# A change to a kernel

A Trainium2 kernel in Tile for eight cores. Each change is traced through the code before it is run; then its result is given, and at the end why.

## The inputs

From the reference program:

~~~python
kernel_name = 'mk_vit_tower_d1_tok_img1024_r4_af52ec'
~~~

The reference program's inputs, by name, type and shape, before any split over the cores:

~~~text
x: bfloat16 [16, 3, 96, 96]
L0_tok_W: bfloat16 [256, 768]
L0_tok_b: bfloat16 [256]
L0_tok_cls_token: bfloat16 [1, 1, 256]
L0_tok_pos_embed: bfloat16 [1, 37, 256]
L0_attn_W_Q: bfloat16 [16, 64, 256]
L0_attn_W_K: bfloat16 [16, 64, 256]
L0_attn_W_V: bfloat16 [16, 64, 256]
L0_attn_W_O: bfloat16 [16, 256, 64]
L0_attn_b_Q: bfloat16 [16, 64]
L0_attn_b_K: bfloat16 [16, 64]
L0_attn_b_V: bfloat16 [16, 64]
L0_attn_b_O: bfloat16 [256]
L0_ffn_W1: bfloat16 [1024, 256]
L0_ffn_b1: bfloat16 [1024]
L0_ffn_W2: bfloat16 [256, 1024]
L0_ffn_b2: bfloat16 [256]
~~~

## The kernel

This version passes the check below.

~~~python
import numpy as np
import ml_dtypes
import concourse.bass as bass
import concourse.tile as tile
from concourse import mybir
from concourse.libnrt import (
    PhysicalAddress,
    get_dma_mask_from_physical,
    logical_to_physical_core_id,
)
F32 = mybir.dt.float32
BF16 = mybir.dt.bfloat16
ALU = mybir.AluOpType
ACTF = mybir.ActivationFunctionType
AX = mybir.AxisListType
NEG = -1.0e30
LN_EPS = 1e-5
Q_EPS = 1e-5
def input_shard_spec():
    return {"x": (("core_a", "core_b", "hbm"), None, None, None)}
def _consts():
    c = np.zeros((128, 680), np.float32)
    c[:, 0:128] = np.eye(128)
    c[0:64, 128:192] = 1.0
    c[64:128, 192:256] = 1.0
    for img in range(2):
        for r in range(37):
            c[r, 256 + 64 * img + r] = 1.0
        c[37, 256 + 64 * img : 256 + 64 * img + 36] = 1.0
        c[38, 256 + 64 * img + 36] = 1.0
    pos = np.array([r + 1 for r in range(36)] + [0])
    m = np.where(pos[None, :] > pos[:, None], NEG, 0.0)
    for h in range(8):
        c[0:37, 384 + 37 * h : 384 + 37 * (h + 1)] = m
    return c
def kernel(tc, ins, outs):
    nc = tc.nc
    out = outs[0]
    x = ins["x"]
    PE = mybir.EngineType.PE
    ctab = nc.inline_tensor(_consts().astype(ml_dtypes.bfloat16), name="ctab")
    from contextlib import ExitStack
    with ExitStack() as st:
        sb = st.enter_context(tc.sbuf_pool(name="sb", bufs=1))
        psH = st.enter_context(tc.psum_pool(name="psH", bufs=1))
        psS = st.enter_context(tc.psum_pool(name="psS", bufs=1))
        psW = st.enter_context(tc.psum_pool(name="psW", bufs=5))
        nc.scalar.preload_act_table_set("natural_log_exp_and_others")
        cst = sb.tile([128, 680], BF16, name="cst")
        nc.scalar.dma_start(out=cst[:], in_=ctab[:, :])
        ident = cst[:, 0:128]
        bones = cst[:, 128:256]
        esel = cst[0:39, 256:384]
        mask = cst[0:37, 384:680]
        wt_nat = sb.tile([128, 2, 768], BF16, name="wt_nat")
        nc.sync.dma_start(out=wt_nat[:], in_=ins["L0_tok_W"][:, :].rearrange("(a p) d -> p a d", p=128))
        x2 = sb.tile([128, 36, 96], BF16, name="x2")
        xv = x[:, :, :, :].rearrange("b c (ph py) w -> py (b c ph) w", py=16)
        for s in range(8):
            eng = (nc.scalar, nc.gpsimd)[s % 2]
            n = 96 - 2 * s
            eng.dma_start(out=x2[s : 128 : 8, :, 0:n], in_=xv[:, :, 2 * s : 96])
        posb = sb.tile([39, 256], BF16, name="posb")
        pe_ = ins["L0_tok_pos_embed"]
        nc.gpsimd.dma_start(out=posb[0:36, :], in_=pe_[0, 1:37, :])
        nc.gpsimd.dma_start(out=posb[36:37, :], in_=pe_[0, 0:1, :])
        nc.gpsimd.dma_start(out=posb[37:38, :], in_=ins["L0_tok_b"][:].unsqueeze(0))
        nc.gpsimd.dma_start(out=posb[38:39, :], in_=ins["L0_tok_cls_token"][0, 0:1, :])
        rows = sb.tile([1, 4, 1024], BF16, name="rows")
        nc.gpsimd.dma_start(out=rows[:, 0, :], in_=ins["L0_attn_b_Q"][:, :].flatten().unsqueeze(0))
        nc.gpsimd.dma_start(out=rows[:, 1, :], in_=ins["L0_attn_b_K"][:, :].flatten().unsqueeze(0))
        nc.gpsimd.dma_start(out=rows[:, 2, :], in_=ins["L0_attn_b_V"][:, :].flatten().unsqueeze(0))
        nc.gpsimd.dma_start(out=rows[:, 3, :], in_=ins["L0_ffn_b1"][:].unsqueeze(0))
        orow = sb.tile([1, 2, 256], BF16, name="orow")
        nc.gpsimd.dma_start(out=orow[:, 0, :], in_=ins["L0_attn_b_O"][:].unsqueeze(0))
        nc.gpsimd.dma_start(out=orow[:, 1, :], in_=ins["L0_ffn_b2"][:].unsqueeze(0))
        wo_nat = sb.tile([128, 2, 16, 64], BF16, name="wo_nat")
        for a in range(2):
            nc.scalar.dma_start(
                out=wo_nat[:, a], in_=ins["L0_attn_W_O"][:, a * 128 : (a + 1) * 128, :].rearrange("i d h -> d i h")
            )
        wT = {}
        for nm in ("Q", "K", "V"):
            wT[nm] = sb.tile([128, 2, 1024], BF16, name=f"w{nm}T")
            nc.sync.dma_start_transpose(out=wT[nm][:], in_=ins[f"L0_attn_W_{nm}"][:, :, :].rearrange("i h m -> (i h) m"))
        w1T = sb.tile([128, 2, 1024], BF16, name="w1T")
        nc.sync.dma_start_transpose(out=w1T[:], in_=ins["L0_ffn_W1"][:, :])
        w2T = sb.tile([128, 8, 256], BF16, name="w2T")
        nc.sync.dma_start_transpose(out=w2T[:], in_=ins["L0_ffn_W2"][:, :])
        ones = sb.tile([128, 128], BF16, name="ones")
        nc.gpsimd.memset(ones[:], 1.0)
        onesf = sb.tile([128, 128], F32, name="onesf")
        nc.gpsimd.memset(onesf[:], 1.0)
        vblk = sb.tile([128, 2, 8, 128], BF16, name="vblk")
        nc.gpsimd.memset(vblk[:], 0.0)
        amat = sb.tile([128, 8, 2, 64], BF16, name="amat")
        nc.gpsimd.memset(amat[:], 0.0)
        zT = sb.tile([128, 8, 2, 64], BF16, name="zT")
        nc.gpsimd.memset(zT[:], 0.0)
        h1T = sb.tile([128, 8, 2, 64], BF16, name="h1T")
        nc.gpsimd.memset(h1T[:], 0.0)
        dummy = sb.tile([128, 1], F32, name="dummy")
        epst = sb.tile([128, 1], F32, name="epst")
        nc.vector.memset(epst[:], LN_EPS)
        gath = sb.tile([128, 8, 256], BF16, name="gath")
        nc.vector.memset(gath[:], 0.0)
        wtT = sb.tile([128, 6, 256], BF16, name="wtT")
        for a in range(2):
            pt = psW.tile([128, 6, 128], BF16, name="pw")
            wv = wt_nat[:, a, :].rearrange("p (c ps j) -> p c j ps", c=3, j=2)
            for cj in range(6):
                nc.tensor.transpose(pt[:, cj, :], wv[:, cj // 2, cj % 2, :], ident)
            (nc.vector.tensor_copy if a == 0 else nc.scalar.copy)(
                out=wtT[:, :, a * 128 : (a + 1) * 128], in_=pt[:]
            )
        H = psH.tile([128, 256], F32, name="H")
        mm = nc.tensor.matmul
        mm(H[:], lhsT=esel, rhs=posb[:], start=True, stop=False, skip_group_check=True)
        for cj in range(6):
            for b in range(2):
                xs = x2[:, b * 18 + (cj // 2) * 6 : b * 18 + (cj // 2) * 6 + 6, :].rearrange(
                    "p ph (pw px) -> p (ph pw) px", px=16
                )[:, :, cj % 2]
                mm(H[64 * b : 64 * b + 36, :], lhsT=xs, rhs=wtT[:, cj, :], start=False, stop=True, skip_group_check=True)
        def layernorm_T(tag):
            stt = sb.tile([128, 6], F32, name=f"st{tag}")
            nc.vector.bn_stats(out=stt[:], in_=H[:])
            mv = sb.tile([128, 2], F32, name=f"mv{tag}")
            nc.vector.bn_aggr(out=mv[:], in_=stt[:])
            rstd = sb.tile([128, 1], F32, name=f"rs{tag}")
            nc.scalar.activation(rstd[:], mv[:, 1:2], ACTF.Ln, bias=epst[:])
            nc.scalar.activation(rstd[:], rstd[:], ACTF.Exp, scale=-0.5)
            xn = sb.tile([128, 256], BF16, name=f"xn{tag}")
            nc.vector.tensor_scalar(
                out=xn[:], in0=H[:], scalar1=mv[:, 0:1], scalar2=rstd[:], op0=ALU.subtract, op1=ALU.mult
            )
            pt = psW.tile([128, 2, 128], BF16, name="pw")
            for k in range(2):
                nc.tensor.transpose(pt[:, k, :], xn[:, k * 128 : (k + 1) * 128], ident)
            xnT = sb.tile([128, 2, 2, 64], BF16, name=f"xnT{tag}")
            nc.vector.tensor_copy(out=xnT[:].rearrange("p k b t -> p k (b t)"), in_=pt[:])
            return xnT
        xnT = layernorm_T("a")
        qk = {}
        for n, nm in enumerate(("Q", "K")):
            qk[nm] = sb.tile([128, 8, 2, 37], BF16, name=f"{nm}T")
            for g in range(2):
                pt = psW.tile([128, 4, 2, 37], F32, name="pw")
                for c in range(4):
                    cc = g * 4 + c
                    sl = slice(cc * 128, (cc + 1) * 128)
                    mm(pt[:, c], lhsT=rows[:, n, sl], rhs=ones[0:1, 0:74], start=True, stop=False)
                    for k in range(2):
                        mm(pt[:, c], lhsT=wT[nm][:, k, sl], rhs=xnT[:, k, :, 0:37], start=False, stop=k == 1)
                (nc.vector.tensor_copy if g == 0 else nc.scalar.copy)(out=qk[nm][:, g * 4 : g * 4 + 4], in_=pt[:])
        S = []
        for par in range(2):
            s = psS.tile([128, 8, 37], F32, name=f"S{par}")
            mm(s[:].rearrange("p c q -> p (c q)"), lhsT=esel[0:37, :], rhs=mask, start=True, stop=False, skip_group_check=True)
            S.append(s)
        for c in range(8):
            for par in range(2):
                ps = slice(64 * par, 64 * par + 64)
                for b in range(2):
                    mm(
                        S[par][64 * b : 64 * b + 37, c, :], lhsT=qk["Q"][ps, c, b, :], rhs=qk["K"][ps, c, b, :],
                        start=False, stop=True, skip_group_check=True,
                    )
        for b in range(2):
            pt = psW.tile([128, 8, 64], F32, name="pw")
            for par in range(2):
                ps = slice(64 * par, 64 * par + 64)
                bv = rows[:, 2, :].rearrange("o (c r h) -> o r c h", r=2, h=64)[:, par]
                mm(pt[ps], lhsT=ones[0:1, 0:64], rhs=bv, start=True, stop=False, skip_group_check=True)
                for k in range(2):
                    wv = wT["V"][:, k, :].rearrange("p (c r h) -> p r c h", r=2, h=64)[:, par]
                    mm(pt[ps], lhsT=xnT[:, k, b, :], rhs=wv, start=False, stop=k == 1, skip_group_check=True)
            for par in range(2):
                ps = slice(64 * par, 64 * par + 64)
                (nc.vector.tensor_copy if par == 0 else nc.scalar.copy)(
                    out=vblk[ps, b, :, 64 * par : 64 * par + 64], in_=pt[ps]
                )
        woT = sb.tile([128, 8, 256], BF16, name="woT")
        for a in range(2):
            pt = psW.tile([128, 8, 128], BF16, name="pw")
            for c in range(8):
                nc.tensor.transpose(pt[:, c, :], wo_nat[:, a, 2 * c : 2 * c + 2, :].rearrange("p i h -> p (i h)"), ident)
            (nc.vector.tensor_copy if a == 0 else nc.scalar.copy)(out=woT[:, :, a * 128 : (a + 1) * 128], in_=pt[:])
        q1 = sb.tile([128, 2, 1024], BF16, name="q1")
        q2 = sb.tile([128, 8, 256], BF16, name="q2")
        for i, (w, q) in enumerate(((w1T, q1), (w2T, q2))):
            wf = w[:].rearrange("p a b -> p (a b)")
            qf = q[:].rearrange("p a b -> p (a b)")
            asum = sb.tile([128, 1], F32, name=f"as{i}")
            scr = sb.tile([128, 2048], BF16, name=f"scr{i}")
            nc.scalar.activation(scr[:], wf, ACTF.Abs, accum_out=asum[:])
            tot = psW.tile([128, 1], F32, name="pw")
            mm(tot[:], lhsT=onesf[:], rhs=asum[:], start=True, stop=True)
            thr = sb.tile([128, 2], F32, name=f"thr{i}")
            nc.vector.tensor_scalar(out=thr[:, 0:1], in0=tot[:], scalar1=0.5 / 262144.0, scalar2=0.5 * Q_EPS, op0=ALU.mult, op1=ALU.add)
            nc.vector.tensor_scalar(out=thr[:, 1:2], in0=tot[:], scalar1=-0.5 / 262144.0, scalar2=-0.5 * Q_EPS, op0=ALU.mult, op1=ALU.add)
            lo = sb.tile([128, 2048], BF16, name=f"lo{i}")
            nc.vector.tensor_scalar(out=lo[:], in0=wf, scalar1=thr[:, 1:2], scalar2=None, op0=ALU.is_lt)
            nc.vector.scalar_tensor_tensor(out=qf, in0=wf, scalar=thr[:, 0:1], in1=lo[:], op0=ALU.is_gt, op1=ALU.subtract)
        for par in range(2):
            mx = sb.tile([128, 8], F32, name=f"mx{par}")
            nc.vector.tensor_reduce(out=mx[:], in_=S[par][:], axis=AX.X, op=ALU.max)
            sd = sb.tile([128, 8, 37], F32, name=f"sd{par}")
            nc.vector.tensor_tensor(
                out=sd[:], in0=S[par][:], in1=mx[:].unsqueeze(2).broadcast_to([128, 8, 37]), op=ALU.subtract
            )
            nc.scalar.activation(amat[:, :, par, 0:37], sd[:], ACTF.Exp, scale=0.125)
        pt = psW.tile([128, 8, 2, 64], BF16, name="pw")
        for c in range(8):
            nc.tensor.transpose(
                pt[:, c].rearrange("p b t -> p (b t)"), amat[:, c].rearrange("p r q -> p (r q)"), ident
            )
        AT = sb.tile([128, 8, 2, 37], BF16, name="AT")
        nc.vector.tensor_copy(out=AT[:, 0:4], in_=pt[:, 0:4, :, 0:37])
        nc.scalar.copy(out=AT[:, 4:8], in_=pt[:, 4:8, :, 0:37])
        for g in range(2):
            cs = slice(g * 4, g * 4 + 4)
            den = psW.tile([128, 4, 2, 37], F32, name="pw")
            mm(den[:].rearrange("p c b t -> p (c b t)"), lhsT=bones, rhs=AT[:, cs].rearrange("p c b t -> p (c b t)"), start=True, stop=True)
            zp = psW.tile([128, 4, 2, 37], F32, name="pw")
            for c in range(4):
                for b in range(2):
                    mm(zp[:, c, b, :], lhsT=vblk[:, b, g * 4 + c, :], rhs=AT[:, g * 4 + c, b, :], start=True, stop=True)
            rden = sb.tile([128, 4, 2, 37], F32, name=f"rden{g}")
            nc.vector.reciprocal(out=rden[:], in_=den[:])
            nc.vector.tensor_tensor(out=zT[:, cs, :, 0:37], in0=zp[:], in1=rden[:], op=ALU.mult)
        mm(H[:], lhsT=ones[0:1, :], rhs=orow[:, 0, :], start=False, stop=True, skip_group_check=True)
        for c in range(8):
            mm(H[:], lhsT=zT[:, c].rearrange("p b t -> p (b t)"), rhs=woT[:, c, :], start=False, stop=True, skip_group_check=True)
        xnT2 = layernorm_T("b")
        for g in range(2):
            pt = psW.tile([128, 4, 2, 37], F32, name="pw")
            for c in range(4):
                cc = g * 4 + c
                sl = slice(cc * 128, (cc + 1) * 128)
                mm(pt[:, c], lhsT=rows[:, 3, sl], rhs=ones[0:1, 0:74], start=True, stop=False)
                for k in range(2):
                    mm(pt[:, c], lhsT=q1[:, k, sl], rhs=xnT2[:, k, :, 0:37], start=False, stop=k == 1)
            dst = h1T[:, g * 4 : g * 4 + 4, :, 0:37]
            if g == 0:
                nc.vector.tensor_scalar(out=dst, in0=pt[:], scalar1=0.0, scalar2=None, op0=ALU.max)
            else:
                nc.scalar.activation(dst, pt[:], ACTF.Relu)
        mm(H[:], lhsT=ones[0:1, :], rhs=orow[:, 1, :], start=False, stop=True, skip_group_check=True)
        for c in range(8):
            mm(H[:], lhsT=h1T[:, c].rearrange("p b t -> p (b t)"), rhs=q2[:, c, :], start=False, stop=True, skip_group_check=True)
        fin = sb.tile([128, 256], BF16, name="fin")
        nc.vector.tensor_copy(out=fin[:], in_=H[:])
        with tc.collective(replica_groups=[list(range(8))], shared_outs=[gath[:]], sems=1) as cc:
            (recv,) = cc.sems
            for arm in tc.SwitchCoreId([mybir.EngineType.Pool]):
                rank = arm.logical % 8
                dst = logical_to_physical_core_id(arm.logical - rank, arm.node_id_4, trn_type="TRN2")
                pa = PhysicalAddress.from_phys(dst)
                mask_e = get_dma_mask_from_physical(arm.pa.phys, dst)
                cc.remote_dma(
                    out_ap=gath[:, rank, :], in_ap=fin[:], remote_sem=recv, local_sem=None,
                    pid=pa.pnc, routing_id=pa.rid, dma_engine_mask=mask_e,
                )
                if rank == 0:
                    total = 0
                    for r in range(8):
                        src = logical_to_physical_core_id(arm.logical + r, arm.node_id_4, trn_type="TRN2")
                        total += bin(get_dma_mask_from_physical(src, dst)).count("1")
                    cc.wait_inc(recv, total, acquire=[gath[:]])
        for b in range(2):
            eng = nc.sync if b == 0 else nc.scalar
            ov = out.rearrange("(r b) t e -> b t r e", b=2)
            eng.dma_start(out=ov[b, 1:37], in_=gath[64 * b : 64 * b + 36])
            eng.dma_start(out=ov[b, 0:1], in_=gath[64 * b + 36 : 64 * b + 37])
~~~

## The check

Each version is built for the chip and then run in the instruction-level simulator with its race detector on. The run must end, and the outputs must be finite and agree with the reference within bounds. A version can fail by a data race, a semaphore race, a deadlock, NaN or inf, wrong values, a read of memory that it has not written, or a refusal by the build. The simulator fills memory that was never written with NaN and refuses most reads of bytes that still belong to an earlier tile. Tile gives a tile its slot at its first write; tiles of one tag take their slots in the order in which the code first writes them, while other ready work may be reordered; a deadlock over slots is found when the kernel is built. The race detector takes semaphore waits and drains, with what follows from them, as order. Queue order serves between TensorE's matmuls and transposes, except in the row-tile case below; on another engine it does not order a compute instruction's write after an earlier compute instruction's read, whatever the distance. It also counts as data races, when nothing orders them, two engines on one PSUM bank and 32-partition quadrant, reads included; two matmuls from different row tiles of one tiling mode into one bank and quadrant; and two Pool instructions in which different Q7 cores both read or both write the same 16 partitions, the cores being counted from each operand's start partition. A wait on an engine's compute instruction covers its earlier compute instructions. Most reads of SBUF or PSUM bytes last written under another tensor's name are refused, padding included.

## Change 1, to the kernel above

~~~diff
--- before.py
+++ after.py
@@ -10,248 +10,365 @@
 )
 F32 = mybir.dt.float32
 BF16 = mybir.dt.bfloat16
+U16 = mybir.dt.uint16
 ALU = mybir.AluOpType
 ACTF = mybir.ActivationFunctionType
 AX = mybir.AxisListType
 NEG = -1.0e30
 LN_EPS = 1e-5
 Q_EPS = 1e-5
+T = 37
+R = 74
+MAGIC = 192.0
 def input_shard_spec():
     return {"x": (("core_a", "core_b", "hbm"), None, None, None)}
 def _consts():
-    c = np.zeros((128, 680), np.float32)
-    c[:, 0:128] = np.eye(128)
-    c[0:64, 128:192] = 1.0
-    c[64:128, 192:256] = 1.0
-    for img in range(2):
-        for r in range(37):
-            c[r, 256 + 64 * img + r] = 1.0
-        c[37, 256 + 64 * img : 256 + 64 * img + 36] = 1.0
-        c[38, 256 + 64 * img + 36] = 1.0
-    pos = np.array([r + 1 for r in range(36)] + [0])
-    m = np.where(pos[None, :] > pos[:, None], NEG, 0.0)
-    for h in range(8):
-        c[0:37, 384 + 37 * h : 384 + 37 * (h + 1)] = m
-    return c
+    a = np.zeros((128, 202), np.float32)
+    a[:, 0:128] = np.eye(128)
+    for b in range(2):
+        for t in range(T):
+            m = 128 + b * T + t
+            a[t, m] = 1.0
+            a[37 if t else 38, m] = 1.0
+    c = np.zeros((128, 293), np.float32)
+    c[0:64, 0:64] = 1.0
+    c[64:128, 64:128] = 1.0
+    for b in range(2):
+        c[np.arange(T), 128 + 64 * b + np.arange(T)] = 1.0
+    c[0:T, 256:293] = np.where(np.arange(T)[None, :] > np.arange(T)[:, None], NEG, 0.0)
+    return a, c
 def kernel(tc, ins, outs):
     nc = tc.nc
     out = outs[0]
     x = ins["x"]
-    PE = mybir.EngineType.PE
-    ctab = nc.inline_tensor(_consts().astype(ml_dtypes.bfloat16), name="ctab")
+    E = mybir.EngineType
+    ca, cb = _consts()
+    ctab_a = nc.inline_tensor(ca.astype(ml_dtypes.bfloat16), name="ctab_a")
+    ctab_b = nc.inline_tensor(cb.astype(ml_dtypes.bfloat16), name="ctab_b")
     from contextlib import ExitStack
     with ExitStack() as st:
         sb = st.enter_context(tc.sbuf_pool(name="sb", bufs=1))
         psH = st.enter_context(tc.psum_pool(name="psH", bufs=1))
-        psS = st.enter_context(tc.psum_pool(name="psS", bufs=1))
-        psW = st.enter_context(tc.psum_pool(name="psW", bufs=5))
+        psS = st.enter_context(tc.psum_pool(name="psS", bufs=2))
+        psW = st.enter_context(tc.psum_pool(name="psW", bufs=3))
+        st.enter_context(tc.manual_schedule(engines={E.PE, E.DVE, E.Activation, E.Pool, E.SP}))
+        mm = nc.tensor.matmul
+        vec, act, pool = nc.vector, nc.scalar, nc.gpsimd
+        def wbank(shape, dt, name="pw"):
+            return psW.tile(shape, dt, name=name)
+        dum = sb.tile([128, 512], BF16, name="dum")
+        vec.memset(dum[:], 0.0)
+        posb = sb.tile([128, 256], BF16, name="posb")
+        vec.memset(posb[:], 0.0)
+        brow = sb.tile([128, 128], BF16, name="brow")
+        vec.memset(brow[:], 0.0)
+        x2 = sb.tile([128, 1184], BF16, name="x2")
+        vec.memset(x2[32:64, :], 0.0)
+        for b in range(2):
+            vec.memset(x2[0:32, b * 592 : b * 592 + 16], 0.0)
+        wt_nat = sb.tile([128, 1792], BF16, name="wt_nat")
+        vec.memset(wt_nat[:, 1536:1792], 0.0)
+        epst = sb.tile([128, 1], F32, name="epst")
+        vec.memset(epst[:], LN_EPS)
+        cst = sb.tile([128, 202], BF16, name="cst")
+        act.dma_start(out=cst[:], in_=ctab_a[:, :])
+        ident = cst[:, 0:128]
+        esel = cst[:, 128:202]
+        for a in range(2):
+            nc.sync.dma_start(
+                out=wt_nat[:, a * 768 : a * 768 + 768], in_=ins["L0_tok_W"][a * 128 : a * 128 + 128, :]
+            )
+        def load_x(eng, b, c):
+            eng.dma_start(
+                out=x2[16 * c : 16 * c + 16, b * 592 + 16 : b * 592 + 592].rearrange("p (h w) -> p h w", w=96),
+                in_=x[b, c, :, :].rearrange("(ph py) w -> py ph w", py=16),
+            )
+        load_x(act, 0, 0)
+        load_x(act, 1, 0)
+        load_x(act, 0, 1)
+        load_x(pool, 1, 1)
+        load_x(pool, 0, 2)
+        load_x(pool, 1, 2)
         nc.scalar.preload_act_table_set("natural_log_exp_and_others")
-        cst = sb.tile([128, 680], BF16, name="cst")
-        nc.scalar.dma_start(out=cst[:], in_=ctab[:, :])
-        ident = cst[:, 0:128]
-        bones = cst[:, 128:256]
-        esel = cst[0:39, 256:384]
-        mask = cst[0:37, 384:680]
-        wt_nat = sb.tile([128, 2, 768], BF16, name="wt_nat")
-        nc.sync.dma_start(out=wt_nat[:], in_=ins["L0_tok_W"][:, :].rearrange("(a p) d -> p a d", p=128))
-        x2 = sb.tile([128, 36, 96], BF16, name="x2")
-        xv = x[:, :, :, :].rearrange("b c (ph py) w -> py (b c ph) w", py=16)
-        for s in range(8):
-            eng = (nc.scalar, nc.gpsimd)[s % 2]
-            n = 96 - 2 * s
-            eng.dma_start(out=x2[s : 128 : 8, :, 0:n], in_=xv[:, :, 2 * s : 96])
-        posb = sb.tile([39, 256], BF16, name="posb")
-        pe_ = ins["L0_tok_pos_embed"]
-        nc.gpsimd.dma_start(out=posb[0:36, :], in_=pe_[0, 1:37, :])
-        nc.gpsimd.dma_start(out=posb[36:37, :], in_=pe_[0, 0:1, :])
-        nc.gpsimd.dma_start(out=posb[37:38, :], in_=ins["L0_tok_b"][:].unsqueeze(0))
-        nc.gpsimd.dma_start(out=posb[38:39, :], in_=ins["L0_tok_cls_token"][0, 0:1, :])
-        rows = sb.tile([1, 4, 1024], BF16, name="rows")
-        nc.gpsimd.dma_start(out=rows[:, 0, :], in_=ins["L0_attn_b_Q"][:, :].flatten().unsqueeze(0))
-        nc.gpsimd.dma_start(out=rows[:, 1, :], in_=ins["L0_attn_b_K"][:, :].flatten().unsqueeze(0))
-        nc.gpsimd.dma_start(out=rows[:, 2, :], in_=ins["L0_attn_b_V"][:, :].flatten().unsqueeze(0))
-        nc.gpsimd.dma_start(out=rows[:, 3, :], in_=ins["L0_ffn_b1"][:].unsqueeze(0))
-        orow = sb.tile([1, 2, 256], BF16, name="orow")
-        nc.gpsimd.dma_start(out=orow[:, 0, :], in_=ins["L0_attn_b_O"][:].unsqueeze(0))
-        nc.gpsimd.dma_start(out=orow[:, 1, :], in_=ins["L0_ffn_b2"][:].unsqueeze(0))
-        wo_nat = sb.tile([128, 2, 16, 64], BF16, name="wo_nat")
+        wnat = {}
+        for nm in ("Q", "K", "V"):
+            wnat[nm] = sb.tile([128, 8, 256], BF16, name=f"w{nm}n")
+        w1n = sb.tile([128, 8, 256], BF16, name="w1n")
+        w2n = sb.tile([128, 2, 1024], BF16, name="w2n")
+        wo_n = sb.tile([128, 2, 16, 64], BF16, name="wo_n")
+        wo_p = sb.tile([128, 16, 2, 64], BF16, name="wo_p")
+        def load_w(nm):
+            nc.sync.dma_start(
+                out=wnat[nm][:], in_=ins[f"L0_attn_W_{nm}"][:, :, :].rearrange("i h m -> (i h) m").rearrange("(c p) m -> p c m", p=128)
+            )
+        load_w("Q")
+        load_w("K")
+        pool.dma_start(out=posb[0:37, :], in_=ins["L0_tok_pos_embed"][0, :, :])
+        pool.dma_start(out=posb[37:38, :], in_=ins["L0_tok_b"][:].unsqueeze(0))
+        pool.dma_start(out=posb[38:39, :], in_=ins["L0_tok_cls_token"][0, 0:1, :])
+        bq_v = lambda nm: ins[f"L0_attn_b_{nm}"][:, :].flatten().rearrange("(c p) -> c p", p=128)
+        pool.dma_start(out=brow[0:8, :], in_=bq_v("Q"))
+        pool.dma_start(out=brow[8:16, :], in_=bq_v("K"))
+        cst2 = sb.tile([128, 293], BF16, name="cst2")
+        pool.dma_start(out=cst2[:], in_=ctab_b[:, :])
+        bones = cst2[:, 0:128]
+        msel = cst2[:, 128:256]
+        mask = cst2[:, 256:293]
+        pool.dma_start(out=brow[16:24, :], in_=bq_v("V"))
+        pool.dma_start(out=brow[24:32, :], in_=ins["L0_ffn_b1"][:].rearrange("(c p) -> c p", p=128))
+        pool.dma_start(out=posb[39:40, :], in_=ins["L0_attn_b_O"][:].unsqueeze(0))
+        pool.dma_start(out=posb[40:41, :], in_=ins["L0_ffn_b2"][:].unsqueeze(0))
+        pool.memset(wnat["V"][0:1, 0, 0:2], 0.0)
+        load_w("V")
+        nc.sync.dma_start(out=w1n[:], in_=ins["L0_ffn_W1"][:, :].rearrange("(c p) m -> p c m", p=128))
+        for r in range(2):
+            nc.sync.dma_start(
+                out=wo_n[:, r].rearrange("p l h -> p (l h)"),
+                in_=ins["L0_attn_W_O"][:, :, :].rearrange("(c r) (g l) h -> r c g (l h)", r=2, l=16)[r],
+            )
+        nc.sync.dma_start(out=w2n[:], in_=ins["L0_ffn_W2"][:, :].rearrange("(a p) f -> p a f", p=128))
+        amat = sb.tile([128, 8, 2, 64], BF16, name="amat")
+        pool.memset(amat[:], 0.0)
+        vblk = sb.tile([128, 2, 8, 128], BF16, name="vblk")
+        pool.memset(vblk[:], 0.0)
+        ones = sb.tile([128, 128], BF16, name="ones")
+        pool.memset(ones[:], 1.0)
+        gath = sb.tile([128, 8, 256], BF16, name="gath")
+        pool.memset(gath[0:R], 0.0)
+        for h in range(2):
+            pool.tensor_copy(out=wo_p[:, 8 * h : 8 * h + 8], in_=wo_n[:, :, 8 * h : 8 * h + 8].rearrange("p r l h -> p l r h"))
+        pd = wbank([128, 512], F32)
+        for _ in range(8):
+            mm(pd[:], lhsT=dum[:, 0:128], rhs=dum[:], start=True, stop=True, skip_group_check=True)
+        wtT = sb.tile([128, 8, 256], BF16, name="wtT")
         for a in range(2):
-            nc.scalar.dma_start(
-                out=wo_nat[:, a], in_=ins["L0_attn_W_O"][:, a * 128 : (a + 1) * 128, :].rearrange("i d h -> d i h")
-            )
+            pt = wbank([128, 8, 128], BF16)
+            for px in range(16):
+                o = 64 * (px % 2)
+                o0 = a * 768 + px
+                nc.tensor.transpose(pt[o : o + 64, px // 2, :], wt_nat[:, o0 : o0 + 1009 : 16], ident)
+            es = slice(a * 128, a * 128 + 128)
+            vec.tensor_copy(out=wtT[:, 0:5, es], in_=pt[:, 0:5])
+            act.copy(out=wtT[:, 5:8, es], in_=pt[:, 5:8])
+            if a == 0:
+                vec.tensor_copy(out=x2[64:128, 0:1183], in_=x2[0:64, 1:1184])
+        H = psH.tile([128, 256], F32, name="H")
+        Hr = H[0:R, :]
+        mm(Hr, lhsT=esel, rhs=posb[:], start=True, stop=False, skip_group_check=True)
+        for a in range(2):
+            for k in range(8):
+                mm(
+                    H[0:R, a * 128 : a * 128 + 128], lhsT=x2[:, 2 * k : 2 * k + 1169 : 16],
+                    rhs=wtT[:, k, a * 128 : a * 128 + 128], start=False, stop=True, skip_group_check=True,
+                )
         wT = {}
-        for nm in ("Q", "K", "V"):
-            wT[nm] = sb.tile([128, 2, 1024], BF16, name=f"w{nm}T")
-            nc.sync.dma_start_transpose(out=wT[nm][:], in_=ins[f"L0_attn_W_{nm}"][:, :, :].rearrange("i h m -> (i h) m"))
-        w1T = sb.tile([128, 2, 1024], BF16, name="w1T")
-        nc.sync.dma_start_transpose(out=w1T[:], in_=ins["L0_ffn_W1"][:, :])
-        w2T = sb.tile([128, 8, 256], BF16, name="w2T")
-        nc.sync.dma_start_transpose(out=w2T[:], in_=ins["L0_ffn_W2"][:, :])
-        ones = sb.tile([128, 128], BF16, name="ones")
-        nc.gpsimd.memset(ones[:], 1.0)
-        onesf = sb.tile([128, 128], F32, name="onesf")
-        nc.gpsimd.memset(onesf[:], 1.0)
-        vblk = sb.tile([128, 2, 8, 128], BF16, name="vblk")
-        nc.gpsimd.memset(vblk[:], 0.0)
-        amat = sb.tile([128, 8, 2, 64], BF16, name="amat")
-        nc.gpsimd.memset(amat[:], 0.0)
-        zT = sb.tile([128, 8, 2, 64], BF16, name="zT")
-        nc.gpsimd.memset(zT[:], 0.0)
-        h1T = sb.tile([128, 8, 2, 64], BF16, name="h1T")
-        nc.gpsimd.memset(h1T[:], 0.0)
-        dummy = sb.tile([128, 1], F32, name="dummy")
-        epst = sb.tile([128, 1], F32, name="epst")
-        nc.vector.memset(epst[:], LN_EPS)
-        gath = sb.tile([128, 8, 256], BF16, name="gath")
-        nc.vector.memset(gath[:], 0.0)
-        wtT = sb.tile([128, 6, 256], BF16, name="wtT")
-        for a in range(2):
-            pt = psW.tile([128, 6, 128], BF16, name="pw")
-            wv = wt_nat[:, a, :].rearrange("p (c ps j) -> p c j ps", c=3, j=2)
-            for cj in range(6):
-                nc.tensor.transpose(pt[:, cj, :], wv[:, cj // 2, cj % 2, :], ident)
-            (nc.vector.tensor_copy if a == 0 else nc.scalar.copy)(
-                out=wtT[:, :, a * 128 : (a + 1) * 128], in_=pt[:]
-            )
-        H = psH.tile([128, 256], F32, name="H")
-        mm = nc.tensor.matmul
-        mm(H[:], lhsT=esel, rhs=posb[:], start=True, stop=False, skip_group_check=True)
-        for cj in range(6):
-            for b in range(2):
-                xs = x2[:, b * 18 + (cj // 2) * 6 : b * 18 + (cj // 2) * 6 + 6, :].rearrange(
-                    "p ph (pw px) -> p (ph pw) px", px=16
-                )[:, :, cj % 2]
-                mm(H[64 * b : 64 * b + 36, :], lhsT=xs, rhs=wtT[:, cj, :], start=False, stop=True, skip_group_check=True)
-        def layernorm_T(tag):
+        def transposes(nm, g):
+            pt = wbank([128, 2, 4, 128], BF16)
+            for c in range(4):
+                for k in range(2):
+                    nc.tensor.transpose(pt[:, k, c, :], wnat[nm][:, 4 * g + c, k * 128 : k * 128 + 128], ident)
+            return pt
+        def evict_w(eng, nm, g, pt):
+            if nm not in wT:
+                wT[nm] = sb.tile([128, 2, 1024], BF16, name=f"w{nm}T")
+            o = wT[nm][:, :, g * 512 : g * 512 + 512]
+            i = pt[:].rearrange("p k c i -> p k (c i)")
+            (vec.tensor_copy if eng is vec else act.copy)(out=o, in_=i)
+        def ln_stats(tag):
             stt = sb.tile([128, 6], F32, name=f"st{tag}")
-            nc.vector.bn_stats(out=stt[:], in_=H[:])
+            vec.bn_stats(out=stt[0:R], in_=Hr)
             mv = sb.tile([128, 2], F32, name=f"mv{tag}")
-            nc.vector.bn_aggr(out=mv[:], in_=stt[:])
+            vec.bn_aggr(out=mv[0:R], in_=stt[0:R])
             rstd = sb.tile([128, 1], F32, name=f"rs{tag}")
-            nc.scalar.activation(rstd[:], mv[:, 1:2], ACTF.Ln, bias=epst[:])
-            nc.scalar.activation(rstd[:], rstd[:], ACTF.Exp, scale=-0.5)
+            act.activation(rstd[0:R], mv[0:R, 1:2], ACTF.Ln, bias=epst[0:R])
+            act.activation(rstd[0:R], rstd[0:R], ACTF.Exp, scale=-0.5)
+            return mv, rstd
+        def ln_apply(tag, mv, rstd):
             xn = sb.tile([128, 256], BF16, name=f"xn{tag}")
-            nc.vector.tensor_scalar(
-                out=xn[:], in0=H[:], scalar1=mv[:, 0:1], scalar2=rstd[:], op0=ALU.subtract, op1=ALU.mult
-            )
-            pt = psW.tile([128, 2, 128], BF16, name="pw")
+            vec.tensor_scalar(
+                out=xn[0:R], in0=Hr, scalar1=mv[0:R, 0:1], scalar2=rstd[0:R], op0=ALU.subtract, op1=ALU.mult
+            )
+            pt = wbank([128, 2, R], BF16)
             for k in range(2):
-                nc.tensor.transpose(pt[:, k, :], xn[:, k * 128 : (k + 1) * 128], ident)
-            xnT = sb.tile([128, 2, 2, 64], BF16, name=f"xnT{tag}")
-            nc.vector.tensor_copy(out=xnT[:].rearrange("p k b t -> p k (b t)"), in_=pt[:])
+                nc.tensor.transpose(pt[:, k, :], xn[0:R, k * 128 : k * 128 + 128], ident[0:R, 0:R])
+            xnT = sb.tile([128, 2, R], BF16, name=f"xnT{tag}")
+            vec.tensor_copy(out=xnT[:], in_=pt[:])
             return xnT
-        xnT = layernorm_T("a")
-        qk = {}
-        for n, nm in enumerate(("Q", "K")):
-            qk[nm] = sb.tile([128, 8, 2, 37], BF16, name=f"{nm}T")
-            for g in range(2):
-                pt = psW.tile([128, 4, 2, 37], F32, name="pw")
+        def prefill(o, r0):
+            mm(o, lhsT=brow[:], rhs=ident[:, r0 : r0 + 4].unsqueeze(2).broadcast_to([128, 4, R]),
+               start=True, stop=False, skip_group_check=True)
+        def bank4(t, i):
+            return t[:, i, 0:296].rearrange("p (c r) -> p c r", c=4)
+        ptq0 = transposes("Q", 0)
+        evict_w(act, "Q", 0, ptq0)
+        mv, rstd = ln_stats("a")
+        ptk0 = transposes("K", 0)
+        evict_w(vec, "K", 0, ptk0)
+        qk_ps = []
+        for g in range(2):
+            t = psS.tile([128, 2, 512], F32, name="S")
+            qk_ps.append(t)
+            for i in range(2):
+                prefill(bank4(t, i), 8 * i + 4 * g)
+        xnT = ln_apply("a", mv, rstd)
+        ptq1 = transposes("Q", 1)
+        evict_w(act, "Q", 1, ptq1)
+        ptk1 = transposes("K", 1)
+        evict_w(vec, "K", 1, ptk1)
+        QT = sb.tile([128, 8, R], BF16, name="QT")
+        KT = sb.tile([128, 8, R], BF16, name="KT")
+        for g in range(2):
+            for i, nm in enumerate(("Q", "K")):
+                o = bank4(qk_ps[g], i)
                 for c in range(4):
-                    cc = g * 4 + c
-                    sl = slice(cc * 128, (cc + 1) * 128)
-                    mm(pt[:, c], lhsT=rows[:, n, sl], rhs=ones[0:1, 0:74], start=True, stop=False)
                     for k in range(2):
-                        mm(pt[:, c], lhsT=wT[nm][:, k, sl], rhs=xnT[:, k, :, 0:37], start=False, stop=k == 1)
-                (nc.vector.tensor_copy if g == 0 else nc.scalar.copy)(out=qk[nm][:, g * 4 : g * 4 + 4], in_=pt[:])
+                        cc = 4 * g + c
+                        mm(o[:, c], lhsT=wT[nm][:, k, cc * 128 : cc * 128 + 128], rhs=xnT[:, k, :],
+                           start=False, stop=k == 1, skip_group_check=True)
+                if i == 0:
+                    vec.tensor_copy(out=QT[:, 4 * g : 4 * g + 4], in_=o)
+                else:
+                    act.copy(out=KT[:, 4 * g : 4 * g + 4], in_=o)
         S = []
-        for par in range(2):
-            s = psS.tile([128, 8, 37], F32, name=f"S{par}")
-            mm(s[:].rearrange("p c q -> p (c q)"), lhsT=esel[0:37, :], rhs=mask, start=True, stop=False, skip_group_check=True)
+        for g in range(2):
+            s = psS.tile([128, 2, 512], F32, name="S")
             S.append(s)
+            sv = [s[:, par, 0:148].rearrange("p (c q) -> p c q", c=4) for par in range(2)]
+            for par in range(2):
+                mm(sv[par], lhsT=msel, rhs=mask.unsqueeze(1).broadcast_to([128, 4, T]), start=True, stop=False, skip_group_check=True)
+            for c in range(4):
+                for par in range(2):
+                    ps = slice(64 * par, 64 * par + 64)
+                    for b in range(2):
+                        rs = slice(b * T, b * T + T)
+                        mm(sv[par][64 * b : 64 * b + T, c, :], lhsT=QT[ps, 4 * g + c, rs], rhs=KT[ps, 4 * g + c, rs],
+                           start=False, stop=True, skip_group_check=True)
+        def softmax(g):
+            sv = S[g][:, :, 0:148].rearrange("p r (c q) -> p r c q", c=4)
+            mx = sb.tile([128, 2, 4], F32, name=f"mx{g}")
+            vec.tensor_reduce(out=mx[:], in_=sv, axis=AX.X, op=ALU.max)
+            sd = sb.tile([128, 2, 4, T], F32, name=f"sd{g}")
+            vec.tensor_tensor(out=sd[:], in0=sv, in1=mx[:].unsqueeze(3).broadcast_to([128, 2, 4, T]), op=ALU.subtract)
+            act.activation(
+                amat[:, 4 * g : 4 * g + 4, :, 0:T].rearrange("p c r q -> p r c q"), sd[:], ACTF.Exp, scale=0.125
+            )
+        softmax(0)
+        ptv = [transposes("V", 0)]
+        evict_w(act, "V", 0, ptv[0])
+        ptv.append(transposes("V", 1))
+        evict_w(vec, "V", 1, ptv[1])
+        softmax(1)
+        for b in range(2):
+            pt = wbank([128, 8, 64], F32)
+            for k in range(2):
+                for par in range(2):
+                    ps = slice(64 * par, 64 * par + T)
+                    wv = wT["V"][:, k, :].rearrange("p (c r h) -> p r c h", r=2, h=64)[:, par]
+                    mm(pt[ps], lhsT=xnT[:, k, b * T : b * T + T], rhs=wv, start=k == 0, stop=k == 1, skip_group_check=True)
+            for par in range(2):
+                ps = slice(64 * par, 64 * par + T)
+                (vec.tensor_copy if par == 0 else act.copy)(out=vblk[ps, b, :, 64 * par : 64 * par + 64], in_=pt[ps])
+        AT = sb.tile([128, 8, 2, T], BF16, name="AT")
+        zT = sb.tile([128, 8, R], BF16, name="zT")
+        def attend_a(g):
+            pt = wbank([128, 4, 2, 64], BF16)
+            for c in range(4):
+                nc.tensor.transpose(pt[:, c].rearrange("p b t -> p (b t)"), amat[:, 4 * g + c].rearrange("p r q -> p (r q)"), ident)
+            vec.tensor_copy(out=AT[:, 4 * g : 4 * g + 4], in_=pt[:, :, :, 0:T])
+        def attend_b(g):
+            cs = slice(4 * g, 4 * g + 4)
+            dz = psS.tile([128, 2, 512], F32, name="S")
+            mm(dz[:, 0, 0:296], lhsT=bones, rhs=AT[:, cs].rearrange("p c b t -> p (c b t)"), start=True, stop=True)
+            zp = bank4(dz, 1)
+            for c in range(4):
+                for b in range(2):
+                    mm(zp[:, c, b * T : b * T + T], lhsT=vblk[:, b, 4 * g + c, :], rhs=AT[:, 4 * g + c, b, :], start=True, stop=True)
+            rden = sb.tile([128, 296], F32, name=f"rden{g}")
+            act.activation(rden[:], dz[:, 0, 0:296], ACTF.Ln)
+            act.activation(rden[:], rden[:], ACTF.Exp, scale=-1.0)
+            vec.tensor_tensor(out=zT[:, cs], in0=zp, in1=rden[:].rearrange("p (c r) -> p c r", c=4), op=ALU.mult)
+        wf = {1: w1n[:].rearrange("p a b -> p (a b)"), 2: w2n[:].rearrange("p a b -> p (a b)")}
+        scl, tern = {}, {}
+        def quant_a(i):
+            ab = sb.tile([128, 2048], BF16, name=f"abs{i}")
+            vec.tensor_scalar(out=ab[:].bitcast(U16), in0=wf[i].bitcast(U16), scalar1=0x7FFF, scalar2=None, op0=ALU.bitwise_and)
+            pt = wbank([128, 512], F32)
+            for j in range(4):
+                mm(pt[:], lhsT=ones[:], rhs=ab[:, j * 512 : j * 512 + 512], start=j == 0, stop=j == 3)
+            tot = sb.tile([128, 1], F32, name=f"tot{i}")
+            scr = sb.tile([128, 512], F32, name=f"scr{i}")
+            act.activation(scr[:], pt[:], ACTF.Copy, accum_out=tot[:])
+            scl[i] = tot
+        def quant_b(i):
+            s = sb.tile([128, 1], F32, name=f"scl{i}")
+            vec.tensor_scalar(out=s[:], in0=scl[i][:], scalar1=1.0 / 262144.0, scalar2=Q_EPS, op0=ALU.mult, op1=ALU.add)
+            vec.reciprocal(out=s[:], in_=s[:])
+            u = sb.tile([128, 2048], BF16, name=f"u{i}")
+            vec.tensor_scalar(out=u[:], in0=wf[i], scalar1=s[:], scalar2=MAGIC, op0=ALU.mult, op1=ALU.add)
+            tern[i] = sb.tile([128, 2048], BF16, name=f"t{i}")
+            vec.tensor_scalar(out=tern[i][:], in0=u[:], scalar1=-MAGIC, scalar2=-1.0, op0=ALU.add, op1=ALU.max)
+        q1 = sb.tile([128, 2, 8, 128], BF16, name="q1")
+        q2 = sb.tile([128, 8, 2, 128], BF16, name="q2")
+        def quant_c(i, h):
+            pt = wbank([128, 8, 128], BF16)
+            for j in range(8):
+                src = tern[1][:].rearrange("p (c k m) -> p c k m", c=8, k=2)[:, j, h] if i == 1 else tern[2][:, h * 1024 + j * 128 : h * 1024 + j * 128 + 128]
+                nc.tensor.transpose(pt[:, j, :], src, ident)
+            dst = q1[:, h] if i == 1 else q2[:, :, h]
+            vec.tensor_scalar(out=dst, in0=pt[:], scalar1=1.0, scalar2=None, op0=ALU.min)
+        woT = sb.tile([128, 16, 8, 16], BF16, name="woT")
+        def wo_part(h, eng):
+            pt = wbank([128, 8, 128], BF16)
+            for l in range(8):
+                nc.tensor.transpose(pt[:, l, :], wo_p[:, 8 * h + l].rearrange("p r h -> p (r h)"), ident)
+            dst = woT[:, 8 * h : 8 * h + 8].rearrange("p l c g -> p l (c g)")
+            (vec.tensor_copy if eng is vec else act.copy)(out=dst, in_=pt[:])
+        def wo_rhs(c):
+            return woT[:, :, c, :].rearrange("p l g -> p g l")
+        attend_a(0)
+        attend_b(0)
+        quant_a(1)
+        attend_a(1)
+        attend_b(1)
+        quant_b(1)
+        wo_part(0, act)
+        wo_part(1, vec)
+        pb = wbank([128, 128], BF16)
+        nc.tensor.transpose(pb[:], brow[:], ident)
+        bvT = sb.tile([128, 8], BF16, name="bvT")
+        vec.tensor_copy(out=bvT[:], in_=pb[:, 16:24])
+        mm(Hr, lhsT=ident[:, 39:40].broadcast_to([128, R]), rhs=posb[:], start=False, stop=True, skip_group_check=True)
         for c in range(8):
-            for par in range(2):
-                ps = slice(64 * par, 64 * par + 64)
-                for b in range(2):
-                    mm(
-                        S[par][64 * b : 64 * b + 37, c, :], lhsT=qk["Q"][ps, c, b, :], rhs=qk["K"][ps, c, b, :],
-                        start=False, stop=True, skip_group_check=True,
-                    )
-        for b in range(2):
-            pt = psW.tile([128, 8, 64], F32, name="pw")
-            for par in range(2):
-                ps = slice(64 * par, 64 * par + 64)
-                bv = rows[:, 2, :].rearrange("o (c r h) -> o r c h", r=2, h=64)[:, par]
-                mm(pt[ps], lhsT=ones[0:1, 0:64], rhs=bv, start=True, stop=False, skip_group_check=True)
+            mm(Hr, lhsT=bvT[:, c : c + 1].broadcast_to([128, R]), rhs=wo_rhs(c), start=False, stop=True, skip_group_check=True)
+        for c in range(8):
+            mm(Hr, lhsT=zT[:, c], rhs=wo_rhs(c), start=False, stop=True, skip_group_check=True)
+        mv, rstd = ln_stats("b")
+        quant_a(2)
+        quant_c(1, 0)
+        quant_c(1, 1)
+        xnT2 = ln_apply("b", mv, rstd)
+        quant_b(2)
+        quant_c(2, 0)
+        quant_c(2, 1)
+        mm(Hr, lhsT=ident[:, 40:41].broadcast_to([128, R]), rhs=posb[:], start=False, stop=True, skip_group_check=True)
+        h1T = sb.tile([128, 8, R], BF16, name="h1T")
+        ft = psS.tile([128, 2, 512], F32, name="S")
+        for g in range(2):
+            prefill(bank4(ft, g), 24 + 4 * g)
+        for g in range(2):
+            o = bank4(ft, g)
+            for c in range(4):
                 for k in range(2):
-                    wv = wT["V"][:, k, :].rearrange("p (c r h) -> p r c h", r=2, h=64)[:, par]
-                    mm(pt[ps], lhsT=xnT[:, k, b, :], rhs=wv, start=False, stop=k == 1, skip_group_check=True)
-            for par in range(2):
-                ps = slice(64 * par, 64 * par + 64)
-                (nc.vector.tensor_copy if par == 0 else nc.scalar.copy)(
-                    out=vblk[ps, b, :, 64 * par : 64 * par + 64], in_=pt[ps]
-                )
-        woT = sb.tile([128, 8, 256], BF16, name="woT")
-        for a in range(2):
-            pt = psW.tile([128, 8, 128], BF16, name="pw")
-            for c in range(8):
-                nc.tensor.transpose(pt[:, c, :], wo_nat[:, a, 2 * c : 2 * c + 2, :].rearrange("p i h -> p (i h)"), ident)
-            (nc.vector.tensor_copy if a == 0 else nc.scalar.copy)(out=woT[:, :, a * 128 : (a + 1) * 128], in_=pt[:])
-        q1 = sb.tile([128, 2, 1024], BF16, name="q1")
-        q2 = sb.tile([128, 8, 256], BF16, name="q2")
-        for i, (w, q) in enumerate(((w1T, q1), (w2T, q2))):
-            wf = w[:].rearrange("p a b -> p (a b)")
-            qf = q[:].rearrange("p a b -> p (a b)")
-            asum = sb.tile([128, 1], F32, name=f"as{i}")
-            scr = sb.tile([128, 2048], BF16, name=f"scr{i}")
-            nc.scalar.activation(scr[:], wf, ACTF.Abs, accum_out=asum[:])
-            tot = psW.tile([128, 1], F32, name="pw")
-            mm(tot[:], lhsT=onesf[:], rhs=asum[:], start=True, stop=True)
-            thr = sb.tile([128, 2], F32, name=f"thr{i}")
-            nc.vector.tensor_scalar(out=thr[:, 0:1], in0=tot[:], scalar1=0.5 / 262144.0, scalar2=0.5 * Q_EPS, op0=ALU.mult, op1=ALU.add)
-            nc.vector.tensor_scalar(out=thr[:, 1:2], in0=tot[:], scalar1=-0.5 / 262144.0, scalar2=-0.5 * Q_EPS, op0=ALU.mult, op1=ALU.add)
-            lo = sb.tile([128, 2048], BF16, name=f"lo{i}")
-            nc.vector.tensor_scalar(out=lo[:], in0=wf, scalar1=thr[:, 1:2], scalar2=None, op0=ALU.is_lt)
-            nc.vector.scalar_tensor_tensor(out=qf, in0=wf, scalar=thr[:, 0:1], in1=lo[:], op0=ALU.is_gt, op1=ALU.subtract)
-        for par in range(2):
-            mx = sb.tile([128, 8], F32, name=f"mx{par}")
-            nc.vector.tensor_reduce(out=mx[:], in_=S[par][:], axis=AX.X, op=ALU.max)
-            sd = sb.tile([128, 8, 37], F32, name=f"sd{par}")
-            nc.vector.tensor_tensor(
-                out=sd[:], in0=S[par][:], in1=mx[:].unsqueeze(2).broadcast_to([128, 8, 37]), op=ALU.subtract
-            )
-            nc.scalar.activation(amat[:, :, par, 0:37], sd[:], ACTF.Exp, scale=0.125)
-        pt = psW.tile([128, 8, 2, 64], BF16, name="pw")
+                    mm(o[:, c], lhsT=q1[:, k, 4 * g + c, :], rhs=xnT2[:, k, :], start=False, stop=k == 1, skip_group_check=True)
+            if g == 0:
+                vec.tensor_scalar(out=h1T[:, 0:4], in0=o, scalar1=0.0, scalar2=None, op0=ALU.max)
+            else:
+                act.activation(h1T[:, 4:8], o, ACTF.Relu)
         for c in range(8):
-            nc.tensor.transpose(
-                pt[:, c].rearrange("p b t -> p (b t)"), amat[:, c].rearrange("p r q -> p (r q)"), ident
-            )
-        AT = sb.tile([128, 8, 2, 37], BF16, name="AT")
-        nc.vector.tensor_copy(out=AT[:, 0:4], in_=pt[:, 0:4, :, 0:37])
-        nc.scalar.copy(out=AT[:, 4:8], in_=pt[:, 4:8, :, 0:37])
-        for g in range(2):
-            cs = slice(g * 4, g * 4 + 4)
-            den = psW.tile([128, 4, 2, 37], F32, name="pw")
-            mm(den[:].rearrange("p c b t -> p (c b t)"), lhsT=bones, rhs=AT[:, cs].rearrange("p c b t -> p (c b t)"), start=True, stop=True)
-            zp = psW.tile([128, 4, 2, 37], F32, name="pw")
-            for c in range(4):
-                for b in range(2):
-                    mm(zp[:, c, b, :], lhsT=vblk[:, b, g * 4 + c, :], rhs=AT[:, g * 4 + c, b, :], start=True, stop=True)
-            rden = sb.tile([128, 4, 2, 37], F32, name=f"rden{g}")
-            nc.vector.reciprocal(out=rden[:], in_=den[:])
-            nc.vector.tensor_tensor(out=zT[:, cs, :, 0:37], in0=zp[:], in1=rden[:], op=ALU.mult)
-        mm(H[:], lhsT=ones[0:1, :], rhs=orow[:, 0, :], start=False, stop=True, skip_group_check=True)
-        for c in range(8):
-            mm(H[:], lhsT=zT[:, c].rearrange("p b t -> p (b t)"), rhs=woT[:, c, :], start=False, stop=True, skip_group_check=True)
-        xnT2 = layernorm_T("b")
-        for g in range(2):
-            pt = psW.tile([128, 4, 2, 37], F32, name="pw")
-            for c in range(4):
-                cc = g * 4 + c
-                sl = slice(cc * 128, (cc + 1) * 128)
-                mm(pt[:, c], lhsT=rows[:, 3, sl], rhs=ones[0:1, 0:74], start=True, stop=False)
-                for k in range(2):
-                    mm(pt[:, c], lhsT=q1[:, k, sl], rhs=xnT2[:, k, :, 0:37], start=False, stop=k == 1)
-            dst = h1T[:, g * 4 : g * 4 + 4, :, 0:37]
-            if g == 0:
-                nc.vector.tensor_scalar(out=dst, in0=pt[:], scalar1=0.0, scalar2=None, op0=ALU.max)
-            else:
-                nc.scalar.activation(dst, pt[:], ACTF.Relu)
-        mm(H[:], lhsT=ones[0:1, :], rhs=orow[:, 1, :], start=False, stop=True, skip_group_check=True)
-        for c in range(8):
-            mm(H[:], lhsT=h1T[:, c].rearrange("p b t -> p (b t)"), rhs=q2[:, c, :], start=False, stop=True, skip_group_check=True)
+            mm(Hr, lhsT=h1T[:, c], rhs=q2[:, c].rearrange("p a d -> p (a d)"), start=False, stop=True, skip_group_check=True)
         fin = sb.tile([128, 256], BF16, name="fin")
-        nc.vector.tensor_copy(out=fin[:], in_=H[:])
-        with tc.collective(replica_groups=[list(range(8))], shared_outs=[gath[:]], sems=1) as cc:
+        vec.tensor_copy(out=fin[0:R], in_=Hr)
+        with tc.collective(replica_groups=[list(range(8))], shared_outs=[gath[0:R]], sems=1) as cc:
             (recv,) = cc.sems
             for arm in tc.SwitchCoreId([mybir.EngineType.Pool]):
                 rank = arm.logical % 8
@@ -259,7 +376,7 @@
                 pa = PhysicalAddress.from_phys(dst)
                 mask_e = get_dma_mask_from_physical(arm.pa.phys, dst)
                 cc.remote_dma(
-                    out_ap=gath[:, rank, :], in_ap=fin[:], remote_sem=recv, local_sem=None,
+                    out_ap=gath[0:R, rank, :], in_ap=fin[0:R, :], remote_sem=recv, local_sem=None,
                     pid=pa.pnc, routing_id=pa.rid, dma_engine_mask=mask_e,
                 )
                 if rank == 0:
@@ -267,9 +384,5 @@
                     for r in range(8):
                         src = logical_to_physical_core_id(arm.logical + r, arm.node_id_4, trn_type="TRN2")
                         total += bin(get_dma_mask_from_physical(src, dst)).count("1")
-                    cc.wait_inc(recv, total, acquire=[gath[:]])
-        for b in range(2):
-            eng = nc.sync if b == 0 else nc.scalar
-            ov = out.rearrange("(r b) t e -> b t r e", b=2)
-            eng.dma_start(out=ov[b, 1:37], in_=gath[64 * b : 64 * b + 36])
-            eng.dma_start(out=ov[b, 0:1], in_=gath[64 * b + 36 : 64 * b + 37])
+                    cc.wait_inc(recv, total, acquire=[gath[0:R]])
+        nc.sync.dma_start(out=out.rearrange("(r b) t e -> (b t) r e", b=2), in_=gath[0:R])
~~~

### Trace

1. Hunks in order.
- Constants: `ctab` [128,680] becomes `ctab_a` [128,202] (identity, `esel`) and `ctab_b` [128,293] (`bones`, `msel`, mask). The token order becomes class token first.
- Pools: `psS` bufs=2, `psW` bufs=3, and `tc.manual_schedule` over five engines.
- Loads: `x2` becomes [128,1184], `wt_nat` [128,1792], biases go to `brow`/`posb`, and weights arrive untransposed.
- Embedding: 64-partition transposes, and H uses rows 0:74.
- - Q/K/V: PE transposes replace DMA transposes; the Q and K bias is added by `prefill`.
- Attention: scores per half in two-bank `S` tiles; the denominator is inverted by Ln/Exp; V's bias moves to H.
- FFN: quantising by rounding with MAGIC, then transposing.
- End: gather and output on `[0:R]` in one DMA.

2. PSUM space. `psH` takes 1 bank. `psS` takes 2 slots of [128,2,512] F32, 4 KiB each, so 4 banks. `psW` takes 3 banks. The total is 8, which the Trainium skill's PSUM page gives as the number present.

3. Can fixed program order deadlock on slots? In `psW`, `pd`=0, embedding a=0 →1, a=1 →2, Q0→0, K0→1, LN→2, Q1→0. Each tile's last reader is written before the third following tile's first write: `evict_w` follows its `transposes`, `quant_a` reads `pt` at once, and `pb` is copied at once. `pd` has no reader and ends with its matmuls. In `psS`, `qk_ps[0]` and `[1]` fill both slots; both are evicted before `S[0]` is written. `S[0]`, `S[1]` are read by `softmax(0)` and `softmax(1)` before `attend_b(0)` writes `dz`. The last user is `ft`. Program order itself is therefore a feasible order, and no cycle appears.

4. Cross-engine queues. SP's `load_w("V")` waits on `pool.memset(wnat["V"][0:1, 0, 0:2], 0.0)`, which stands behind Pool DMAs that wait on early Vector memsets and on no SP load. Later Pool `tensor_copy` into `wo_p` waits on SP's `wo_n` loads, which do not wait on Pool beyond that memset. No loop exists. Every Pool compute operand starts at partition 0, so each core stays with its own partitions.

5. Is `x2` fully written? Columns 0:16 and 592:608 of rows 0:32 are zeroed; rows 32:64 are zeroed in full. The loads fill rows 16c..16c+15, columns 16:592 and 608:1184. Rows 48:64 stay zero. The upper half is `x2[64:128, 0:1183]`; the largest index read is 14+1168=1182. Closed: the unwritten column 1183 is never read.

6. Embedding indices. `2 * k : 2 * k + 1169 : 16` has 74 entries; entry 0 is the zero class slot, entry 1 begins at 16, entry 37 at 592 is the second image's class slot. The upper half holds the pixel one to the right, matching `o = 64 * (px % 2)`. The transposes read `o0 : o0 + 1009 : 16`, 64 entries; last for a=1, px=15 is 783+1008=1791, inside 1792. For a=0, rows 48..63 are the other half's finite weights, multiplied by the zero rows of `x2`. `posb` is cleared before its loads, and `esel` is zero from row 39 on. Values agree.

7. Two engines read one `pt` bank in the same quadrants: `vec.tensor_copy(out=wtT[:, 0:5, es]...` and `act.copy(out=wtT[:, 5:8, es]...`. Could that collide? Tile serialises same-bank pairs of two engines within one tensor, and a fixed schedule does not print any removal of its semaphores. Elsewhere, Q/K, `dz` and `ft` place the two readers in separate banks, and V's two evictions are in separate quadrants.

8. LayerNorm works on rows 0:74 throughout, with `ident[0:R, 0:R]`; the count 74 is even and the second run starts at byte 148, so the skill's pairing rule for 2-byte transposes holds.

9. Bias and accumulation bits. `prefill` gives out[m,c,r] = `brow[r0+c, m]`; rows 8i+4g are Q and K, rows 24+4g are `b1`. One start=True covers 296 columns, then start=False matmuls add. For V, k=0 sets start separately in quadrants 0–1 and 2–3, so neither clears the other. In `zp` each start=True is a complete single-matmul result in its own columns.

10. Scores. The `msel` matmul covers all 128 partitions and 148 columns, so rows 37..63 read as 0, not stale. The 64-row matmuls for par=0 write bank 0 and par=1 bank 1; two row tiles never share a bank. The mask is now `t' > t` with class first, the same relation as the old `pos`. Rows outside tokens give exp(0)=1 but `AT` takes only columns 0:37; `amat` columns 37:64 are zero from the memset.

11. Softmax operands: `sv` [128,2,4,37] has three free dims across two banks, which the skill permits to be read in one instruction. The max operand is broadcast from SBUF, so only one PSUM input exists. The Exp output steps 64, 128, 1, also three dims.

12. Denominator and V bias. Each real row contains exp(0)=1, so Ln sees at least 1 and Exp(-Ln) is finite. Weights sum to one, hence V's bias passes through as `bvT` times W_O; `pb[:, 16:24]` is column c, partition p = feature 128c+p. This matches the layout of `woT`.

13. W_O. `wo_n` partition is (c g), head 2c+r, output 16g+l. After transposing, `woT[(r h), l, c, g]`; `wo_rhs(c)` orders g then l, giving 256 outputs in order. Open question: the DMA pairs out [128,1024] with in [8,16,1024]. The element counts are both 131072 and walk in the same order, but the builder's shape rule is not printed; the Trainium skill does not say. (c g) cannot merge, because c steps 32768 elements and g covers 16·1024=16384.

14. Quantising. Near 192 bf16 spacing is 1, so `u` is the rounded w·s plus 192; ties at 192.5 go to 192, as strict `is_gt` did. Max -1 before and min 1 after the transpose give the ternary values. The bit-and on U16 clears signs exactly, and four accumulated matmuls plus `accum_out` add 128·4·512 = 262144 values, agreeing with the divisor. `q1[:, h]` holds [m, c, f] and `q2[:, :, h]` holds [f, j, d], as their matmuls need.

15. Ending. `fin[0:R]`, `gath[0:R]`, `remote_dma`, `acquire` and the output all agree on 74 rows. `(b t)` merges, since b steps 37·256 and t 256. `gath[0:R]` is zeroed by Pool before the collective, as Vector did before.

16. Weighing. No ordering, initialisation, slot or value fault was found. The riskiest new access is the row-tiled scores writing start=False into `S`, closed by `sv[par]` lying in separate banks after the full `msel` matmul. What remains is a possible refusal, chiefly the `wo_n` DMA's differing shapes, followed by stride-0 weights and the integer immediate; no printed line decides these. The forecast is a pass.

Verdict before the run: it passes the check (chance of passing: 73 in 100).

### Result

The version passed the check.

## Why change 1 passed

A near version read memory that it had not written, or went out of bounds:

~~~text
concourse.bass_interp.WorkerFailure: Worker process crashed during simulation: 8 (exit code 1)
Worker 8 raised RuntimeError: Attempt to read data for sbuf tensor gath_624 (id: 66) accessed memory that's uninitialized
~~~

From that version to this one:

~~~diff
--- before.py
+++ after.py
@@ -134,4 +134,6 @@
         ones = sb.tile([128, 128], BF16, name="ones")
         pool.memset(ones[:], 1.0)
+        gath = sb.tile([128, 8, 256], BF16, name="gath")
+        pool.memset(gath[0:R], 0.0)
         for h in range(2):
             pool.tensor_copy(out=wo_p[:, 8 * h : 8 * h + 8], in_=wo_n[:, :, 8 * h : 8 * h + 8].rearrange("p r l h -> p l r h"))
@@ -367,5 +369,4 @@
         fin = sb.tile([128, 256], BF16, name="fin")
         vec.tensor_copy(out=fin[0:R], in_=Hr)
-        gath = sb.tile([128, 8, 256], BF16, name="gath")
         with tc.collective(replica_groups=[list(range(8))], shared_outs=[gath[0:R]], sems=1) as cc:
             (recv,) = cc.sems
~~~

The easiest break is the ending. In every arm `dst` is built from `arm.logical - rank`, so all eight senders write `gath[0:R, rank, :]` on the rank-0 core only. Yet the final `nc.sync.dma_start(out=..., in_=gath[0:R])` is outside the arms and runs on every core. On rank 0 all eight slots arrive, and `cc.wait_inc(recv, total, acquire=[gath[0:R]])` makes that read wait for them. On the other seven nothing ever arrives. `wait_inc` only declares a count and writes no bytes, so the wait cannot help there.

What keeps the read legal is `pool.memset(gath[0:R], 0.0)`: it covers exactly the 74 partitions and all 8 slots that the output DMA reads, under the same tensor name.

The near version differs only by lacking that memset, its `gath` tile being declared late. Its run stopped with a read of `gath_624` that was "uninitialized". The message does not name the instruction. The output DMA is the only instruction that reads `gath`, and on rank 0 it waits for all eight slots, so the reader is that DMA on a core other than rank 0. The rule that memory must be written before it is read comes from the check. The kernel before the change had the same protection in `nc.vector.memset(gath[:], 0.0)`.

The other risks close as traced: eight PSUM banks, and slots released in program order.

The trace in hindsight. Right forecast, but the trace did not isolate the access that the near run broke. Step 15 comes nearest: it notes that `gath[0:R]` is zeroed by Pool before the collective. It does not say that only rank 0 receives data while all eight cores read the buffer. Step 16 named the row-tiled scores instead and called that access new, although the kernel before already wrote such scores with `start=False` into a separate bank per `par`; only the shared two-bank tile is new.

The recounted numbers hold: 8 banks, index 1182 in `x2`, 1791 in `wt_nat`, 131072 elements, 262144 summed values. 

Step 13 left the `wo_n` DMA's shape rule open, and step 16 left the stride-0 weights and the integer immediate open. The pass settles that the build accepted all three. Step 7 rested on unseen behaviour of `tc.manual_schedule`; the simulator reported no race, which settles nothing about the chip.

To carry over. When a gather sends only to one core but the read of its destination buffer stands outside the arms, check that every other core writes the whole range read; a declared count orders the read and fills nothing.
